# A change to a kernel

A Trainium2 kernel in raw Bass. Each change is traced through the code before it is run; then its result is given, and at the end why.

## The inputs

The reference program's inputs, by name, type and shape:

~~~text
x: float32 [8, 128, 128, 128]
L0_conv_f: float32 [12]
L1_conv_a1: float32 [1, 128, 64, 2]
L1_conv_b1: float32 [64, 128, 32, 2]
L1_conv_c1: float32 [32, 64, 32, 2]
L1_conv_d1: float32 [32, 64, 1, 2]
L1_conv_a2: float32 [1, 128, 64, 2]
L1_conv_b2: float32 [64, 128, 32, 2]
L1_conv_c2: float32 [32, 64, 32, 2]
L1_conv_d2: float32 [32, 64, 1, 2]
~~~

## The kernel

This version passes the check below. Parts that the changes do not touch are left out, as marked.

~~~python
from contextlib import ExitStack
import concourse.bass as bass
from concourse import mybir
F32 = mybir.dt.float32
F16 = mybir.dt.float16
AX = mybir.AxisListType
ALU = mybir.AluOpType
ACT = mybir.ActivationFunctionType
B, C, H, W = 8, 128, 128, 128
TAPS = 12
UPS = 2 * H + TAPS - 2
TAIL = UPS - 2 * 128
IMGS = 4
QUADS = C // IMGS
NQ = B * QUADS
# ... lines 16 to 19 left out
TR = IMGS * TAIL
# ... lines 21 to 24 left out
X_SCALE = 128.0
UNITS6 = 16
HALF = 4
SLOTS = 2 * HALF
UNIT_PAIR = (0, 1, 2) * 5 + (1,)
AUX = 3
YQ = 16
APP1_AT, OUT_AT, APP0_AT = (3, 3, 5, 5), (7, 7, 9, 9), (11, 11, 14, 14)
ON_PE = bass.OrderedEngineSet([mybir.EngineType.PE])
# ... lines 34 to 37 left out
def carry(eng, carried):
    eng.sem_inc(carried, 1)
def phase1(nc, x, ut_d, dt_d, dtail_d, mask_d, dfth_d, dftw_d, ones_d, x1, spec):
    with ExitStack() as ctx:
        def sb(name, shape, dt_=F32):
            return ctx.enter_context(nc.sbuf_tensor(name, shape, dt_))
        def sem(name):
            return ctx.enter_context(nc.semaphore(name))
        ring = ctx.enter_context(nc.psum_tensor("ring1", [128, 4, 2, 512], F32))
        ut = sb("ut", [128, UPS])
        dt = sb("dt", [128, LO + H - HI0])
        dtail = sb("dtail", [TR, IMGS * TLN + TLN])
        mask = sb("mask", [TR, IMGS, TAIL])
        dfth = sb("dfth", [128, 128])
        dftw = sb("dftw", [128, 2, 128])
        ones = sb("ones", [128, 128])
        xb = sb("xb", [128, SLOTS, IMGS, W])
        x1b = sb("x1b", [128, SLOTS, IMGS, W])
        g = sb("g", [128, 2, IMGS, W])
        uth = sb("uth", [128, 2, UPS], F16)
        dth = sb("dth", [128, 2, LO + H - HI0], F16)
        dtailh = sb("dtailh", [TR, 2, IMGS * TLN + TLN], F16)
        A = sb("A", [128, 2, 2, IMGS, UPS], F16)
        At = sb("At", [128, 2, 2, IMGS, TAIL], F16)
        Y = sb("Y", [128, 2, 2, IMGS, 2, UPS], F16)
        Yb = sb("Yb", [128, 2, 2, 2, IMGS, TAIL], F16)
        L = sb("L", [128, 2, 2, UPS])
        Lt = sb("Lt", [TR, UPS])
        Yf = sb("Yf", [128, IMGS, 2, UPS])
        Yt = sb("Yt", [TR, 2, 2, UPS], F16)
        Ytf = sb("Ytf", [TR, 2, UPS])
        Yc = sb("Yc", [TR, 2, 2, IMGS, TAIL], F16)
        Z = sb("Z", [128, 2, 2, 2, IMGS, H], F16)
        Zt = sb("Zt", [TR, 2, 2, H], F16)
        fm = sb("fm", [128, 6])
# ... lines 73 to 79 stand in the diff
        tot = sb("tot", [128, HALF, 2])
        sq = sb("sq", [128, HALF])
        var = sb("var", [128, HALF])
        std = sb("std", [128, HALF])
        rstd = sb("rstd", [128, 2, HALF])
        nmr = sb("nmr", [128, 2, HALF])
        st2 = sb("st2", [128, QUADS, 2, 3])
        sm2 = sb("sm2", [128, 2, QUADS, 2])
        mvx = sb("mvx", [128, 2, QUADS, IMGS])
        tt2 = sb("tt2", [128, 5])
        rs2 = sb("rs2", [128, 3])
        c_ld = sem("c_ld")
# ... lines 92 to 98 stand in the diff
        e_ah, e_al, e_at = sem("e_ah"), sem("e_al"), sem("e_at")
        e_l, e_lt = sem("e_l"), sem("e_lt")
        e_yf, e_yha, e_yhp, e_yl = sem("e_yf"), sem("e_yha"), sem("e_yhp"), sem("e_yl")
        e_ytf, e_yth, e_ytl, e_yb, e_yc = [sem(n) for n in ("e_ytf", "e_yth", "e_ytl", "e_yb", "e_yc")]
        e_zh, e_zl, e_zth, e_ztl = sem("e_zh"), sem("e_zl"), sem("e_zth"), sem("e_ztl")
        e_x1, e_g, e_p6, e_s6 = sem("e_x1"), sem("e_g"), sem("e_p6"), sem("e_s6")
        k_f, k_bn, k_sm, k_mv, k_tot, k_m2, k_var, k_sd, k_rs, k_nm = [sem(n) for n in (
            "k_f", "k_bn", "k_sm", "k_mv", "k_tot", "k_m2", "k_var", "k_sd", "k_rs", "k_nm")]
        b_bn, b_sm, b_x, b_tot, b_m2, b_dif, b_var, b_sd, b_rs, b_dc = [sem(n) for n in (
            "b_bn", "b_sm", "b_x", "b_tot", "b_m2", "b_dif", "b_var", "b_sd", "b_rs", "b_dc")]
        carried = [sem(f"carried_{n}") for n in ("pool", "dve")]
        x_v = x.rearrange("b c h w -> h (b c) w")
        ld_consts = ((ut, ut_d), (dt, dt_d), (dtail, dtail_d), (mask, mask_d), (dfth, dfth_d), (dftw, dftw_d),
                     (ones, ones_d))
        def pair_of(k, u):
            return (9 * k + u) % 4
        def steps(eng, first, body, last, drain, hinted=False):
            def loop(end):
                if hinted:
                    return nc.Fori(0, end, engines=ON_PE, hint_back_edge=True)
                return eng.Fori(0, end)
            first()
            with loop(B - 1) as b:
# ... lines 122 to 124 left out
            with loop(3) as i:
                body(4 * (B - 1) + i, lambda k: 8 * i + 3 + k, None)
# ... lines 127 to 130 left out
        def _(sp):
            def load(p, slot):
                sp.dma_start(xb[:, 2 * slot:2 * slot + 2].rearrange("p q i w -> p (q i) w"),
                             x_v[:, bass.ds(8 * p, 8), :]).then_inc(x_ld[slot], 16)
            def store(h, par):
                sp.wait_ge(e_x1, 4 * h + 4)
# ... lines 137 to 153 stand in the diff
                for dst, src in ld_consts:
                    sp.dma_start(dst[:], src).then_inc(c_ld, 16)
                load(2, 2)
                load(3, 3)
            def body(t, jq, s6):
                for i in range(4):
                    sp.wait_ge(e_x1, 8 * t + 2 + 2 * i)
# ... lines 161 to 163 left out
                if s6 is not None:
                    store_spectra(s6)
            def drain():
                store(63, 1)
# ... lines 168 to 174 stand in the diff
            def ground(q, k, half):
                if k % HALF == 0:
                    pool.wait_ge(k_nm, half + 1)
                wait(pool, p_s1, 2 * (q - 1))
                carry(pool, carried[0])
                pool.tensor_scalar(g[:, k % 2].rearrange("p i w -> p (i w)"),
                                   xb[:, k % SLOTS].rearrange("p i w -> p (i w)"),
                                   rstd[:, k // HALF % 2, k % HALF:k % HALF + 1],
                                   nmr[:, k // HALF % 2, k % HALF:k % HALF + 1],
                                   ALU.mult, ALU.add).then_inc(g_ok, 1)
            def step(q, k, half=None):
                e = k % 2
                def high(m):
                    pool.wait_ge(e_yf, 4 * q + m + 1)
                    carry(pool, carried[0])
                    pool.tensor_copy(Y[:, e, 0, m], Yf[:, m]).then_inc(e_yhp, 1)
                def low(m):
                    if m % 2:
                        pool.wait_ge(e_yha, 2 * q + m // 2 + 1)
                    else:
                        pool.wait_ge(e_yhp, 2 * q + m // 2 + 1)
                    pool.tensor_tensor(Y[:, e, 1, m], Yf[:, m], Y[:, e, 0, m], ALU.subtract).then_inc(e_yl, 1)
# ... lines 197 to 208 stand in the diff
                ground(0, 0, 0)
                ground(1, 1, 0)
                for q in range(4):
                    step(q, q, (q + 2) // HALF)
            def body(t, jq, s6):
                for k in range(8):
                    step(8 * t + 4 + k, k + 4, 2 * t + (6 + k) // HALF)
            def last():
                for k in range(4):
                    step(252 + k, k + 4, 63 if k < 2 else None)
            steps(pool, first, body, last, lambda: None)
        @block.tensor
        def _(pe):
            def pairs(out, data, const, start=False, stop=False):
                for n, (v, c) in enumerate(((0, 0), (0, 1), (1, 0))):
                    mm = pe.matmul(out, data(v), const(c), start=(start and n == 0), stop=(stop and n == 2),
                                   skip_group_check=True)
                return mm
            def up_rows(q, k, n, pr):
                for m in range(2):
                    mm = pe.matmul(ring[:, pr, m, 0:UPS], g[:, k % 2, 2 * n + m, :], ut[:], start=True, stop=True)
                mm.then_inc(p_s1, 1)
            def up_cols(k, m, pr):
                for t in range(2):
                    mm = pairs(ring[:, pr, t, 0:UPS], lambda v: A[:, k % 2, v, m, 128 * t:128 * t + 128],
                               lambda v: uth[:, v, :], start=True, stop=True)
                mm.then_inc(p_s2, 1)
            def down_rows(q, o, pr):
                for m in range(IMGS):
# ... lines 238 to 244 left out
                for wt in range(2):
                    bank = ring[:, pr, wt, :]
                    mm = pairs(bank.rearrange("p (i h) -> p i h", i=IMGS)[:, :, TL0:H],
                               lambda v: Yt[:, o, v, 128 * wt:128 * wt + 128],
                               lambda v: dtailh[:, v, 0:IMGS * TLN], stop=True)
                mm.then_inc(p_s3, 1)
            def tails(e, o, pr, up, down):
                if down:
# ... lines 253 to 256 left out
                    mm = pairs(zt[:, TL0:H], lambda v: Yc[:, o, v].rearrange("p i t -> p (i t)"),
                               lambda v: dtailh[:, v, IMGS * TLN:], stop=True)
                if up:
                    mm = pairs(ring[0:TR, pr, 1, 0:UPS], lambda v: At[:, e, v].rearrange("p i t -> p (i t)"),
                               lambda v: uth[:, v, :], start=True, stop=True)
                if up or down:
                    mm.then_inc(p_tl, 1)
            def down_cols(o, pr):
                bank = ring[:, pr, 0, :]
                for m in range(IMGS):
                    for t, (lo, hi) in enumerate(((0, LO), (HI0, W))):
                        pairs(bank[:, 128 * m + lo:128 * m + hi], lambda v: Z[:, o, v, t, m, :],
# ... lines 269 to 277 stand in the diff
                    if after is not None:
                        pe.wait_ge(e_s6, UNITS6 * after + 13)
                    up_cols(k, 0, pr[0])
                    wait(pe, e_yf, 4 * q)
                    if after is not None:
                        pe.wait_ge(e_s6, UNITS6 * after + 14)
                    up_cols(k, 1, pr[1])
                if up:
                    pe.wait_ge(e_al, 2 * q + 2)
                else:
                    pe.wait_ge(e_ytf, NQ)
                    pe.wait_ge(e_ztl, NQ - 1)
# ... lines 290 to 310 stand in the diff
                if up:
                    pe.wait_ge(e_at, q + 1)
                tails(e, o, pr[3], up, down)
                if nxt:
                    pe.wait_ge(g_ok, q + 2)
                    pe.wait_ge(e_yf, 4 * q + 1)
                    up_rows(q + 1, k + 1, 0, pr[4])
                if up:
                    pe.wait_ge(e_yf, 4 * q + 2)
                    up_cols(k, 2, pr[5])
                    if down:
                        pe.wait_ge(e_zl, q)
                    up_cols(k, 3, pr[6])
                if nxt:
                    pe.wait_ge(e_ytf, q + 1)
# ... lines 326 to 358 stand in the diff
                                  start=True, stop=True)
                        mm = pe.matmul(ring[:, pr, 1, 128 * n:128 * n + 128], G[:, 64 + s, :],
                                       dftw[:, 0 if s == 0 else 1, :], start=True, stop=True)
                    mm.then_inc(p_s6, 1)
            def first():
                pe.wait_ge(c_ld, 16 * len(ld_consts))
                pe.wait_ge(c_up, 1)
                pe.wait_ge(k_mv, 1)
                pe.matmul(ring[:, 0, 1, 400:400 + 2 * HALF], ones[:], mv[:].rearrange("p q s -> p (q s)"),
                          start=True, stop=True).then_inc(p_st, 1)
                pe.wait_ge(g_ok, 1)
# ... lines 370 to 380 stand in the diff
            def last():
                for k in range(4):
                    step(252 + k, k + 4, nxt=k < 3)
# ... lines 384 to 390 stand in the diff
        def _(act):
            def root(h):
                act.wait_ge(k_var, h + 1)
                act.activation(std[:], var[:], ACT.Sqrt).then_inc(k_sd, 1)
# ... lines 395 to 401 stand in the diff
                    act.wait_ge(p_s2, 4 * q + m + 1)
                    wait(act, e_yf, 4 * q + m - 1)
                    act.activation(L[:, m % 2], ring[:, pr[u], :, 0:UPS], ACT.Copy, scale=SLOPE).then_inc(e_l, 1)
                def high(m):
                    act.wait_ge(e_yf, 4 * q + m + 1)
                    act.activation(Y[:, e, 0, m], Yf[:, m], ACT.Copy).then_inc(e_yha, 1)
                if up:
                    sloped(0, 0)
# ... lines 410 to 415 stand in the diff
                        act.activation(Yb[:, o, :, t], Y[:, o, :, :, t, 256:UPS], ACT.Copy).then_inc(e_yb, 1)
                    act.wait_ge(p_s3, q)
                    act.activation(Z[:, o, 0].rearrange("p t i h -> p t (i h)"), ring[:, pr[2]], ACT.Copy
                                   ).then_inc(e_zh, 1)
                if up:
                    high(1)
                if up:
                    act.wait_ge(p_tl, q + 1)
                    wait(act, e_ytf, q)
                    act.activation(Lt[:], ring[0:TR, pr[3], 1, 0:UPS], ACT.Copy, scale=SLOPE).then_inc(e_lt, 1)
                if down:
                    act.wait_ge(p_tl, q + 1)
                    act.activation(Zt[:, o, 0, :], ring[0:TR, pr[3], 0, 0:H], ACT.Copy).then_inc(e_zth, 1)
                if nxt:
                    a_high(q + 1, k + 1, 0, pr[4])
# ... lines 431 to 452 stand in the diff
                    act.wait_ge(p_s6, UNITS6 * b + j + 1)
                    if j >= 2:
                        act.wait_ge(e_s6, UNITS6 * b + j - 1)
                    act.activation(psb[:, j % 2, :], ring[:, pair_of(5, 9 + j), 0, :], ACT.Copy,
                                   scale=rs2[:, 0:1]).then_inc(e_p6, 1)
            def first():
                root(0)
# ... lines 460 to 470 stand in the diff
            def last():
                for k in range(4):
                    step(252 + k, k + 4, nxt=k < 3, j5=26 + k)
            def drain():
                step(NQ, 0, up=False, nxt=False, j5=30)
                step(NQ + 1, 1, up=False, nxt=False, down=False, j5=31, batch=B - 1)
                spectra(B - 1)
            steps(act, first, body, last, drain)
        @block.vector
        def _(dve):
            def x_stats(loads, par, part):
                dve.wait_ge(x_ld[2 * par + part], 16 * loads)
                carry(dve, carried[1])
                for n in (2 * part, 2 * part + 1):
                    dve.bn_stats(st[:, n].rearrange("p v s -> p (v s)"),
                                 xb[:, par * HALF + n].rearrange("p i w -> p (i w)")).then_inc(k_bn, 1)
            def x_sums(h):
                dve.wait_ge(k_bn, 4 * h + 4)
                wait(dve, p_st, h)
                carry(dve, carried[1])
                dve.tensor_tensor(mv[:, :, 0], st[:, :, 0, 1], st[:, :, 1, 1], ALU.add)
                dve.tensor_tensor(sm[:, 0], st[:, :, :, 1], st[:, :, :, 1], ALU.mult).then_inc(k_sm, 1)
                dve.wait_ge(k_sm, 2 * h + 1)
                dve.scalar_tensor_tensor(out=sm[:, 1], in0=st[:, :, :, 2], scalar=1.0 / 256, in1=sm[:, 0],
                                         op0=ALU.mult, op1=ALU.add).then_inc(k_sm, 1)
                dve.wait_ge(k_sm, 2 * h + 2)
                dve.tensor_tensor(mv[:, :, 1], sm[:, 1, :, 0], sm[:, 1, :, 1], ALU.add).then_inc(k_mv, 1)
            def stats_copy(h, pr):
                dve.wait_ge(p_st, h + 1)
                carry(dve, carried[1])
                dve.tensor_scalar(tot[:].rearrange("p q s -> p (q s)"), ring[:, pr, 1, 400:400 + 2 * HALF], 0.5, None,
                                  ALU.mult).then_inc(k_tot, 1)
            def stats_var(h):
                dve.wait_ge(k_tot, h + 1)
                dve.tensor_tensor(sq[:], tot[:, :, 0], tot[:, :, 0], ALU.mult).then_inc(k_m2, 1)
                dve.wait_ge(k_m2, 2 * h + 1)
                dve.tensor_tensor(var[:], tot[:, :, 1], sq[:], ALU.subtract).then_inc(k_m2, 1)
                dve.wait_ge(k_m2, 2 * h + 2)
                dve.tensor_scalar(var[:], var[:], 0.0, EPS, ALU.max, ALU.add).then_inc(k_var, 1)
            def stats_out(h, par):
                dve.wait_ge(k_sd, h + 1)
                if not isinstance(h, int) or h >= 2:
                    dve.wait_ge(g_ok, 4 * (h - 1))
                dve.reciprocal(rstd[:, par, :], std[:]).then_inc(k_rs, 1)
                dve.wait_ge(k_rs, h + 1)
                dve.scalar_tensor_tensor(out=nmr[:, par, :], in0=tot[:, :, 0], scalar=-1.0, in1=rstd[:, par, :],
                                         op0=ALU.mult, op1=ALU.mult).then_inc(k_nm, 1)
            def batch_in(b):
                dve.wait_ge(b_bn, QUADS * (b + 1))
                wait(dve, p_st2, b)
                carry(dve, carried[1])
                wide = [128, QUADS, IMGS]
                dve.tensor_tensor(mvx[:, 0], st2[:, :, 0, 1:2].to_broadcast(wide), st2[:, :, 1, 1:2].to_broadcast(wide),
                                  ALU.add)
                dve.tensor_tensor(sm2[:, 0], st2[:, :, :, 1], st2[:, :, :, 1], ALU.mult).then_inc(b_sm, 1)
                dve.wait_ge(b_sm, 2 * b + 1)
                dve.scalar_tensor_tensor(out=sm2[:, 1], in0=st2[:, :, :, 2], scalar=1.0 / 256, in1=sm2[:, 0],
                                         op0=ALU.mult, op1=ALU.add).then_inc(b_sm, 1)
                dve.wait_ge(b_sm, 2 * b + 2)
                dve.tensor_tensor(mvx[:, 1], sm2[:, 1, :, 0:1].to_broadcast(wide), sm2[:, 1, :, 1:2].to_broadcast(wide),
                                  ALU.add).then_inc(b_x, 1)
            def batch_out(b, pr):
                dve.wait_ge(p_st2, b + 1)
                carry(dve, carried[1])
                dve.tensor_scalar(tt2[:, 0:2], ring[:, pr, 1, 500:502], 0.5, None, ALU.mult).then_inc(b_tot, 1)
                dve.wait_ge(b_tot, b + 1)
                dve.tensor_tensor(tt2[:, 2:3], tt2[:, 0:1], tt2[:, 0:1], ALU.mult).then_inc(b_m2, 1)
                dve.wait_ge(b_m2, b + 1)
                dve.tensor_tensor(tt2[:, 3:4], tt2[:, 1:2], tt2[:, 2:3], ALU.subtract).then_inc(b_dif, 1)
                dve.wait_ge(b_dif, b + 1)
                dve.tensor_scalar(tt2[:, 3:4], tt2[:, 3:4], 0.0, EPS, ALU.max, ALU.add).then_inc(b_var, 1)
                dve.wait_ge(b_sd, b + 1)
                dve.reciprocal(rs2[:, 0:1], tt2[:, 4:5]).then_inc(b_rs, 1)
                dve.wait_ge(b_rs, b + 1)
                dve.tensor_scalar(rs2[:, 1:2], rs2[:, 0:1], -1.0, None, ALU.mult)
                dve.scalar_tensor_tensor(out=rs2[:, 2:3], in0=tt2[:, 0:1], scalar=-float(H * W),
                                         in1=rs2[:, 0:1], op0=ALU.mult, op1=ALU.mult).then_inc(b_dc, 1)
                dve.wait_ge(b_dc, b + 1)
            def a_low(q, k, n, pr):
                dve.wait_ge(e_ah, 2 * q + n + 1)
                dve.tensor_tensor(A[:, k % 2, 1, 2 * n:2 * n + 2, :], ring[:, pr, :, 0:UPS],
                                  A[:, k % 2, 0, 2 * n:2 * n + 2, :], ALU.subtract).then_inc(e_al, 1)
            def y_tail(o, q):
                dve.wait_ge(e_ytl, q)
                wide = [TR, 2, IMGS, TAIL]
                dve.tensor_tensor(Yc[:, o], Yt[:, o, :, 256:UPS].unsqueeze(2).to_broadcast(wide),
                                  mask[:].unsqueeze(1).to_broadcast(wide), ALU.mult).then_inc(e_yc, 1)
            def step(q, k, up=True, nxt=True, down=True, rows=True, j5=None, half=None, loads=1, stored=None,
# ... lines 559 to 564 stand in the diff
                    dve.tensor_tensor(Yf[:, m], ring[:, pr[u], :, 0:UPS], L[:, m % 2], ALU.max).then_inc(e_yf, 1)
                if up:
                    yf(0, 0)
# ... lines 568 to 580 stand in the diff
                                      Z[:, o, 0].rearrange("p t i h -> p t (i h)"), ALU.subtract).then_inc(e_zl, 1)
                    dve.wait_ge(e_zth, q)
                    dve.tensor_tensor(Zt[:, o, 1, :], ring[0:TR, pr[3], 0, 0:H], Zt[:, o, 0, :],
                                      ALU.subtract).then_inc(e_ztl, 1)
                if up:
                    dve.wait_ge(e_lt, q + 1)
# ... lines 587 to 612 stand in the diff
                    if stored is not None:
                        dve.wait_ge(x1_st[stored[0]], 16 * stored[1] + 16)
# ... lines 615 to 623 stand in the diff
                    n0 = 1 if j == 0 else 0
                    if j == 0:
# ... lines 626 to 634 stand in the diff
                dve.wait_ge(c_ld, 16 * len(ld_consts))
                dve.tensor_reduce(fm[:, 0:1], ut[:], AX.X, ALU.max)
                dve.tensor_reduce(fm[:, 1:2], ut[:], AX.X, ALU.min).then_inc(k_f, 1)
# ... lines 638 to 657 left out
                x_stats(1, 0, 0)
                x_stats(1, 0, 1)
                x_sums(0)
                stats_copy(0, 0)
                stats_var(0)
                stats_out(0, 0)
                a_low(0, 0, 0, pair_of(-1, 4))
                a_low(0, 0, 1, pair_of(-1, 7))
                for q in range(4):
                    step(q, q, down=q >= 1, rows=q >= 2, j5=q - 2, half=1)
            def body(t, jq, s6):
                for k in range(8):
                    j5 = jq(k) - 1 if s6 is None else (jq(k) - 1) % QUADS
                    step(8 * t + 4 + k, k + 4, j5=j5, half=2 * t + 2 + k // HALF, loads=t + 2,
                         stored=(1 - k // HALF, t + k // HALF) if k % HALF == 1 else None, batch=s6 if k == 5 else None)
                    if k == 5 and s6 is not None:
                        spectra(s6)
            def last():
                for k in range(4):
                    step(252 + k, k + 4, nxt=k < 3, j5=26 + k, stored=(1, 31) if k == 1 else None)
            def drain():
                step(NQ, 0, up=False, nxt=False, j5=30)
                step(NQ + 1, 1, up=False, nxt=False, down=False, j5=31, batch=B - 1)
                spectra(B - 1)
# ... lines 682 to 684 left out
        def sb(name, shape, dt=F32):
            return ctx.enter_context(nc.sbuf_tensor(name, shape, dt))
# ... lines 687 to 693 left out
def factors(nc, bst_d, cst_d, dst_d, am_d, alt_d, b_hi, b_lo, w_hi, w_lo, am):
    with ExitStack() as ctx:
        def sb(name, shape, dt=F32):
            return ctx.enter_context(nc.sbuf_tensor(name, shape, dt))
        def sem(name):
            return ctx.enter_context(nc.semaphore(name))
        ps = ctx.enter_context(nc.psum_tensor("ps_w", [128, 8, 512], F32))
# ... lines 701 to 731 left out
        def _(pe):
            pe.wait_ge(f_neg, 1)
            for u in range(16):
# ... lines 735 to 738 left out
                for n in range(8):
                    mm = pe.matmul(ps[:, u % 8, 64 * n:64 * n + 64], cst[r, 8 * (u % 8) + n, :], dst[r, :],
                                   start=True, stop=True)
                mm.then_inc(f_wp, 1)
        @block.gpsimd
        def _(pool):
            pool.wait_ge(f_ext, 1)
            pool.partition_all_reduce(top[:], ext[:], 128, bass.bass_isa.ReduceOp.absmax).then_inc(f_top, 1)
        @block.scalar
        def _(act):
            act.wait_ge(f_sc, 1)
            for z in range(2):
                act.activation(b_hi[:, z], stage[:, z], ACT.Copy, scale=inv[:, 0:1]).then_inc(f_hi, 1)
        @block.vector
        def _(dve):
# ... lines 754 to 783 left out
            dve.tensor_scalar(back[:], mag[:, 0:1], mag[:, 1:2], X_SCALE, ALU.mult, ALU.mult).then_inc(k[4], 1)
# ... lines 785 to 806 left out
def modes(nc, spec, b_hi, b_lo, w_hi, w_lo, am, fd):
    with ExitStack() as ctx:
        def sb(name, shape, dt=F32):
            return ctx.enter_context(nc.sbuf_tensor(name, shape, dt))
        def sem(name):
            return ctx.enter_context(nc.semaphore(name))
        ring = ctx.enter_context(nc.psum_tensor("ring2", [128, 4, 2, 512], F32))
# ... lines 814 to 816 left out
        xin = sb("xin", [128, 2, B, 2, MODES])
        xs = sb("xs", [128, 2, MODES, 2, 2, B], F16)
        pout = sb("pout", [128, 2, 2, B, MODES])
        ft = sb("ft", [128, 2, B, 2, MODES])
# ... lines 821 to 832 left out
        carried = sem("carried2")
# ... lines 834 to 842 left out
        def _(sp):
            def load(s, z):
                sp.dma_start(xin[:, z].rearrange("p b r y -> p (b r y)"),
                             spec[bass.ds(64 * z + s, 1)].rearrange("s c b m -> (s c) (b m)")).then_inc(x_ld[z], 16)
            def store(s):
                sp.wait_ge(e_aux, first_aux(s + 1) + 8)
                for z in range(2):
                    sp.dma_start(fd[:, bass.ds(64 * z + s, 1)].rearrange("b s o m -> (s o) b m"),
# ... lines 851 to 856 left out
            with sp.Fori(1, MODES - 1) as s:
# ... lines 858 to 866 left out
        def _(pool):
            def current(s, z):
                for part, w in ((0, w_hi), (1, w_lo)):
                    pool.tensor_copy(wcur[:, z, part, :], w[:, z, bass.ds(s, 1)].rearrange("p s v y -> p (s v y)")
                                     ).then_inc(w_cur[z], 1)
            def convert(s, z):
# ... lines 873 to 876 left out
                carry(pool, carried)
# ... lines 878 to 885 left out
            with pool.Fori(1, MODES) as s:
                pool.wait_ge(p_bld, 32 * s - 16)
                carry(pool, carried)
                current(s, 0)
                pool.wait_ge(p_bld, 32 * s)
                carry(pool, carried)
# ... lines 892 to 895 left out
        def _(pe):
            def build(s, n):
# ... lines 898 to 902 left out
                elif n >= 3:
                    pe.wait_ge(e_lo, 16 * s + n - 2)
                elif n == 0 and not isinstance(s, int):
                    pe.wait_ge(e_lo, 16 * s - 3)
                elif n == 1:
                    wait(pe, e_lo, 16 * s)
                for k in range(4):
                    for part, (b, w) in enumerate(((b_hi, 0), (b_hi, 1), (b_lo, 0))):
                        for t in range(2):
                            r = slice(64 * t, 64 * t + 64)
                            mm = pe.matmul(ring[:, UNIT_PAIR[n], t, 128 * k:128 * k + 128], b[r, z, 4 * u + k, :],
                                           wcur[r, z, w, :], start=(part == 0), stop=(part == 2))
                            if k == 3 and part == 2:
                                mm.then_inc(p_bld, 1)
            def apply(s, z, j, g, bank):
# ... lines 918 to 921 left out
                for n in range(YQ):
# ... lines 923 to 926 left out
                    mm = pe.matmul(o[:, 0:16], Ml[:, z, y, :], xs[:, z, y, 0].rearrange("p r b -> p (r b)"),
                                   start=False, stop=True)
                mm.then_inc(p_aux, 1)
            def out(j, g, bank):
                pe.wait_ge(e_aux, g - 1)
                u, h = divmod(j, 2)
                for z in range(2):
                    for r in range(2):
                        mm = pe.matmul(ring[:, AUX, bank, 256 * z:256 * z + 256], am[:, z, r, C * u:C * u + C],
                                       pout[:, z, r, 4 * h:4 * h + 4, :].rearrange("p b y -> p (b y)"),
                                       start=(r == 0), stop=(r == 1))
                mm.then_inc(p_aux, 1)
# ... lines 939 to 952 left out
            with nc.Fori(1, MODES, engines=ON_PE, hint_back_edge=True) as s:
# ... lines 954 to 966 left out
        def _(act):
# ... lines 968 to 985 left out
            with act.Fori(1, MODES) as s:
# ... lines 987 to 995 left out
        def _(dve):
# ... lines 997 to 1037 left out
            with dve.Fori(2, MODES) as s:
# ... lines 1039 to 1043 left out
def phase3(nc, fd, x1, iy_d, ix_d, out):
    with ExitStack() as ctx:
        def sb(name, shape):
            return ctx.enter_context(nc.sbuf_tensor(name, shape, F32))
        def sem(name):
            return ctx.enter_context(nc.semaphore(name))
        ring = ctx.enter_context(nc.psum_tensor("ring3", [128, 8, 512], F32))
        iy = sb("iy", [128, W])
        ix = sb("ix", [128, H])
        F = sb("F", [128, 2, C, 2 * MODES])
        zb = sb("zb", [128, 2, IMGS * H])
# ... lines 1055 to 1067 left out
        def _(sp):
# ... lines 1069 to 1074 left out
            def load_x(h, e):
                for n in range(2):
                    sp.dma_start(xq[:, e, 8 * n:8 * n + 8, :],
                                 x1[:, bass.ds(16 * h + 8 * n, 8), :]).then_inc(r_ld, 16)
            def store(h, e):
                sp.wait_ge(e_o, 4 * (h + 1))
                sp.dma_start(out_v[:, bass.ds(16 * h, 16), :], xq[:, e]).then_inc(o_st[e % 2], 16)
            for e in range(2):
                sp.sem_inc(o_st[e], 16)
# ... lines 1084 to 1107 left out
        def _(pe):
            pe.wait_ge(c_ld, 32)
            def quad(q, k, first):
                if k < 64:
# ... lines 1112 to 1114 left out
                    for m in range(IMGS):
                        mm = pe.matmul(ring[:, k % 4, 128 * m:128 * m + 128], F[:, k // 32, 4 * (k % 32) + m, :],
                                       ix[:], start=True, stop=True)
                    mm.then_inc(p_z, 1)
            def final(q, k):
                pe.wait_ge(e_z, q + 1)
                wait(pe, e_o, q - 3)
                for m in range(IMGS):
                    mm = pe.matmul(ring[:, 4 + k % 4, 128 * m:128 * m + 128], zb[:, k % 2, 128 * m:128 * m + 128], iy[:],
                                   start=True, stop=True)
                mm.then_inc(p_o, 1)
# ... lines 1126 to 1161 left out
def layouts(inputs):
# ... lines 1163 to 1173 left out
    for m in range(IMGS):
        rows = slice(TAIL * m, TAIL * m + TAIL)
# ... lines 1176 to 1181 left out
    dfth = np.concatenate([cos[:, 0:65], sin[:, 1:64]], axis=1)
# ... lines 1183 to 1189 left out
    rows = (np.arange(64), np.concatenate([[0], np.arange(63, 0, -1)]))
# ... lines 1191 to 1219 left out
~~~

## The check

Each version is built for the chip and then run in the instruction-level simulator with its race detector on. The run must end, and the outputs must be finite and agree with the reference within bounds. A version can fail by a data race, a semaphore race, a deadlock, NaN or inf, wrong values, a read of memory that it has not written, or a refusal by the build. The simulator fills memory that was never written with NaN and refuses most reads of bytes that still belong to an earlier tile.

## Change 1, to the kernel above

~~~diff
--- before.py
+++ after.py
@@ -73,7 +73,7 @@
         fac = sb("fac", [128, 2])
         G = sb("G", [128, 128, C])
         psb = sb("psb", [128, 2, 512])
-        sp_out = sb("sp_out", [128, 2, 2, 4, 128])
+        sp_out = sb("sp_out", [128, 4, 2, 4, 128])
         st = sb("st", [128, HALF, 2, 3])
         sm = sb("sm", [128, 2, HALF, 2])
         mv = sb("mv", [128, HALF, 2])
@@ -92,7 +92,7 @@
         c_up = sem("c_up")
         x_ld = [sem(f"x_ld{n}") for n in range(4)]
         x1_st = [sem("x1_st0"), sem("x1_st1")]
-        sp_st = [sem("sp_st0"), sem("sp_st1")]
+        sp_st = [sem(f"sp_st{n}") for n in range(4)]
         g_ok = sem("g_ok")
         p_s1, p_s2, p_s3, p_tl, p_s4, p_s5, p_s6 = [sem(n) for n in ("p_s1", "p_s2", "p_s3", "p_tl", "p_s4", "p_s5", "p_s6")]
         p_st, p_st2 = sem("p_st"), sem("p_st2")
@@ -137,17 +137,18 @@
                 sp.dma_start(x1[:, bass.ds(16 * h, 16), :],
                              x1b[:, 4 * par:4 * par + 4].rearrange("p q i w -> p (q i) w")).then_inc(x1_st[par], 16)
             def store_spectra(b):
-                with sp.Fori(0, UNITS6 // 2) as j2:
-                    for e in range(2):
-                        j = 2 * j2 + e
+                with sp.Fori(0, UNITS6 // 4) as j4:
+                    for e in range(4):
+                        j = 4 * j4 + e
                         sp.wait_ge(e_s6, UNITS6 * b + j + 1)
                         for z in range(2):
                             sp.dma_start(spec[bass.ds(64 * z + 4 * j, 4), :, bass.ds(b, 1), :]
                                          .rearrange("s c o m -> c s (o m)"),
                                          sp_out[:, e, z]).then_inc(sp_st[e], 16)
             def first():
+                for e in range(4):
+                    sp.sem_inc(sp_st[e], 32)
                 for e in range(2):
-                    sp.sem_inc(sp_st[e], 32)
                     sp.sem_inc(x1_st[e], 16)
                 load(0, 0)
                 load(1, 1)
@@ -168,7 +169,8 @@
                 store_spectra(B - 1)
                 for e in range(2):
                     sp.wait_ge(x1_st[e], 16 * 33)
-                    sp.wait_ge(sp_st[e], 32 + 2 * 16 * B * UNITS6 // 2)
+                for e in range(4):
+                    sp.wait_ge(sp_st[e], 32 + 2 * 16 * B * UNITS6 // 4)
             steps(sp, first, body, lambda: store(62, 0), drain)
         @block.gpsimd
         def _(pool):
@@ -197,12 +199,14 @@
                 high(0)
                 low(0)
                 low(1)
+                if half is not None and k % HALF == 3:
+                    ground(q + 1, k + 1, half)
                 pool.wait_ge(e_yth, q + 1)
                 pool.tensor_tensor(Yt[:, e, 1, :], Ytf[:, e, :], Yt[:, e, 0, :], ALU.subtract).then_inc(e_ytl, 1)
                 high(2)
                 low(2)
                 low(3)
-                if half is not None:
+                if half is not None and k % HALF != 2:
                     ground(q + 2, k + 2, half)
             def first():
                 pool.wait_ge(c_ld, 16 * len(ld_consts))
@@ -269,9 +273,16 @@
                               lambda v: dth[:, v, LO * t:LO * t + hi - lo], start=(m == 0 and t == 0))
                 pairs(bank.rearrange("p (i w) -> p i w", i=IMGS)[:, :, TL0:W], lambda v: Zt[:, o, v, :],
                       lambda v: dtailh[:, v, 0:IMGS * TLN], stop=True).then_inc(p_s4, 1)
-            def step(q, k, up=True, nxt=True, down=True, rows=True, next_half=None, batch=None, after=None):
+            def step(q, k, up=True, nxt=True, down=True, rows=True, next_half=None, last_half=None, batch=None,
+                     after=None):
                 e, o = k % 2, 1 - k % 2
                 pr = [pair_of(k, u) for u in range(9)]
+                def row_transform():
+                    pe.wait_ge(e_x1, q - 1)
+                    for m in range(IMGS):
+                        mm = pe.matmul(ring[:, pr[8], 1, 128 * m:128 * m + 128], x1b[:, (k - 2) % SLOTS, m, :],
+                                       dfth[:], start=True, stop=True)
+                    mm.then_inc(p_s5, 1)
                 if up:
                     pe.wait_ge(e_al, 2 * q + 1)
                     wait(pe, e_yf, 4 * q - 1)
@@ -290,21 +301,13 @@
                 if down:
                     if after is not None:
                         pe.wait_ge(e_s6, UNITS6 * after + 15)
+                    if last_half is not None:
+                        pe.wait_ge(k_tot, last_half + 1)
                     down_rows(q, o, pr[2])
                 wait(pe, e_x1, q - 1)
                 wait(pe, e_g, q - 2)
                 if after is not None:
                     pe.wait_ge(e_s6, UNITS6 * after + 16)
-                if next_half is not None:
-                    pe.wait_ge(k_mv, next_half + 1)
-                    pe.matmul(ring[:, pr[3], 1, 400:400 + 2 * HALF], ones[:], mv[:].rearrange("p q s -> p (q s)"),
-                              start=True, stop=True).then_inc(p_st, 1)
-                if batch is not None:
-                    pe.wait_ge(b_x, batch + 1)
-                    for s in range(2):
-                        mm = pe.matmul(ring[:, pr[3], 1, 500 + s:501 + s], mvx[:, s].rearrange("p q i -> p (q i)"),
-                                       ones[:, 0:1], start=True, stop=True)
-                    mm.then_inc(p_st2, 1)
                 if down:
                     pe.wait_ge(e_yb, 2 * q)
                     pe.wait_ge(e_yc, q)
@@ -326,33 +329,43 @@
                     if down:
                         pe.wait_ge(e_ztl, q)
                     if next_half is not None:
-                        pe.wait_ge(k_tot, next_half + 1)
-                    if batch is not None:
-                        pe.wait_ge(b_tot, batch + 1)
+                        pe.wait_ge(k_mv, next_half + 1)
+                        pe.matmul(ring[:, pr[7], 1, 400:400 + 2 * HALF], ones[:],
+                                  mv[:].rearrange("p q s -> p (q s)"), start=True, stop=True).then_inc(p_st, 1)
                     up_rows(q + 1, k + 1, 1, pr[7])
                     pe.wait_ge(e_al, 2 * q + 3)
+                if batch is not None:
+                    row_transform()
                 if down:
                     pe.wait_ge(e_zl, q)
                     pe.wait_ge(e_ztl, q)
                     if not up:
                         pe.wait_ge(e_yf, 4 * NQ)
                     down_cols(o, pr[8])
-                if rows:
-                    pe.wait_ge(e_x1, q - 1)
-                    for m in range(IMGS):
-                        mm = pe.matmul(ring[:, pr[8], 1, 128 * m:128 * m + 128], x1b[:, (k - 2) % SLOTS, m, :],
-                                       dfth[:], start=True, stop=True)
-                    mm.then_inc(p_s5, 1)
+                if rows and batch is None:
+                    row_transform()
             def spectra(b, q):
-                if q is not None:
-                    pe.wait_ge(e_yf, 4 * q + 4)
-                    pe.wait_ge(e_al, 2 * q + 4)
-                    pe.wait_ge(e_x1, q)
                 pe.wait_ge(e_g, QUADS * (b + 1))
                 for j in range(UNITS6):
                     pr = pair_of(5, 9 + j)
                     if j >= 4:
                         pe.wait_ge(e_s6, UNITS6 * b + j - 3)
+                    elif j == 2:
+                        pe.wait_ge(b_tot, b + 1)
+                    elif j == 1:
+                        if q is not None:
+                            pe.wait_ge(e_al, 2 * q + 4)
+                        pe.wait_ge(b_x, b + 1)
+                        for n in range(2):
+                            mm = pe.matmul(ring[:, pair_of(5, 11), 1, 500 + n:501 + n],
+                                           mvx[:, n].rearrange("p q i -> p (q i)"), ones[:, 0:1],
+                                           start=True, stop=True)
+                        mm.then_inc(p_st2, 1)
+                    if q is not None:
+                        if j < 2:
+                            pe.wait_ge(e_yf, 4 * q + 3 + j)
+                        elif j == 3:
+                            pe.wait_ge(e_x1, q)
                     for n in range(4):
                         s = 4 * j + n
                         pe.matmul(ring[:, pr, 0, 128 * n:128 * n + 128], G[:, s, :], dftw[:, 0, :],
@@ -370,11 +383,13 @@
                 up_rows(0, 0, 0, pair_of(-1, 4))
                 up_rows(0, 0, 1, pair_of(-1, 7))
                 for q in range(4):
-                    step(q, q, down=q >= 1, rows=q >= 2, next_half=1 if q == 2 else None)
+                    step(q, q, down=q >= 1, rows=q >= 2, next_half=1 if q == 2 else None,
+                         last_half=1 if q == 3 else None)
             def body(t, jq, s6):
                 for k in range(8):
                     q = 8 * t + 4 + k
                     step(q, k + 4, next_half=2 * t + 2 + k // HALF if k % HALF == 2 else None,
+                         last_half=2 * t + 2 + k // HALF if k % HALF == 3 else None,
                          batch=s6 if k == 5 else None, after=s6 if k == 6 else None)
                     if k == 5 and s6 is not None:
                         spectra(s6, q)
@@ -384,7 +399,6 @@
             def drain():
                 step(NQ, 0, up=False, nxt=False)
                 step(NQ + 1, 1, up=False, nxt=False, down=False, batch=B - 1)
-                pe.wait_ge(b_tot, B)
                 spectra(B - 1, None)
             steps(pe, first, body, last, drain, hinted=True)
         @block.scalar
@@ -395,7 +409,7 @@
             def a_high(q, k, n, pr):
                 act.wait_ge(p_s1, 2 * q + n + 1)
                 act.activation(A[:, k % 2, 0, 2 * n:2 * n + 2, :], ring[:, pr, :, 0:UPS], ACT.Copy).then_inc(e_ah, 1)
-            def step(q, k, up=True, nxt=True, down=True, rows=True, j5=None, next_half=None, batch=None):
+            def step(q, k, up=True, nxt=True, down=True, rows=True, j5=None, last_half=None, batch=None):
                 e, o = k % 2, 1 - k % 2
                 pr = [pair_of(k, u) for u in range(9)]
                 def sloped(m, u):
@@ -410,6 +424,8 @@
                     act.wait_ge(e_al, 2 * q + 2)
                     act.activation(At[:, e], A[:, e, :, :, 256:UPS], ACT.Copy).then_inc(e_at, 1)
                     sloped(1, 1)
+                if last_half is not None:
+                    root(last_half)
                 if down:
                     act.wait_ge(e_yl, 4 * q)
                     for t in range(2):
@@ -431,22 +447,20 @@
                 if up:
                     act.wait_ge(e_ytf, q + 1)
                     act.activation(Yt[:, e, 0, :], Ytf[:, e, :], ACT.Copy).then_inc(e_yth, 1)
-                if batch is not None:
-                    act.wait_ge(b_var, batch + 1)
-                    act.activation(tt2[:, 4:5], tt2[:, 3:4], ACT.Sqrt, scale=X_SCALE ** 2).then_inc(b_sd, 1)
                 if up:
                     sloped(2, 5)
                     sloped(3, 6)
                     high(3)
                 if nxt:
                     a_high(q + 1, k + 1, 1, pr[7])
-                if next_half is not None:
-                    root(next_half)
                 if rows:
                     act.wait_ge(p_s5, q - 1)
                     act.activation(G[:, :, bass.ds(4 * j5, IMGS)],
                                    ring[:, pr[8], 1, :].rearrange("p (i s) -> p s i", i=IMGS),
                                    ACT.Copy).then_inc(e_g, 1)
+                if batch is not None:
+                    act.wait_ge(b_var, batch + 1)
+                    act.activation(tt2[:, 4:5], tt2[:, 3:4], ACT.Sqrt, scale=X_SCALE ** 2).then_inc(b_sd, 1)
             def spectra(b):
                 act.wait_ge(b_dc, b + 1)
                 for j in range(UNITS6):
@@ -460,11 +474,11 @@
                 a_high(0, 0, 0, pair_of(-1, 4))
                 a_high(0, 0, 1, pair_of(-1, 7))
                 for q in range(4):
-                    step(q, q, down=q >= 1, rows=q >= 2, j5=q - 2, next_half=1 if q == 2 else None)
+                    step(q, q, down=q >= 1, rows=q >= 2, j5=q - 2, last_half=1 if q == 3 else None)
             def body(t, jq, s6):
                 for k in range(8):
                     j5 = jq(k) - 1 if s6 is None else (jq(k) - 1) % QUADS
-                    step(8 * t + 4 + k, k + 4, j5=j5, next_half=2 * t + 2 + k // HALF if k % HALF == 2 else None,
+                    step(8 * t + 4 + k, k + 4, j5=j5, last_half=2 * t + 2 + k // HALF if k % HALF == 3 else None,
                          batch=s6 if k == 5 else None)
                     if k == 5 and s6 is not None:
                         spectra(s6)
@@ -559,6 +573,11 @@
                      batch=None):
                 e, o = k % 2, 1 - k % 2
                 pr = [pair_of(k, u) for u in range(9)]
+                def x1_stats():
+                    dve.wait_ge(e_x1, q - 1)
+                    carry(dve, carried[1])
+                    dve.bn_stats(st2[:, bass.ds(j5, 1)].rearrange("p o v s -> p (o v s)"),
+                                 x1b[:, (k - 2) % SLOTS].rearrange("p i w -> p (i w)")).then_inc(b_bn, 1)
                 def yf(m, u):
                     dve.wait_ge(e_l, 4 * q + m + 1)
                     wait(dve, e_yl, 4 * (q - 1) + m + 1)
@@ -568,13 +587,13 @@
                     yf(1, 1)
                 if down:
                     y_tail(o, q)
-                if rows:
-                    dve.wait_ge(e_x1, q - 1)
-                    carry(dve, carried[1])
-                    dve.bn_stats(st2[:, bass.ds(j5, 1)].rearrange("p o v s -> p (o v s)"),
-                                 x1b[:, (k - 2) % SLOTS].rearrange("p i w -> p (i w)")).then_inc(b_bn, 1)
-                if batch is not None:
-                    batch_in(batch)
+                sums = half is not None and k % HALF == 2
+                if sums:
+                    x_sums(half)
+                elif rows:
+                    x1_stats()
+                if half is not None and k % HALF == 3:
+                    stats_out(half, (k // HALF + 1) % 2)
                 if down:
                     dve.wait_ge(e_zh, q)
                     dve.tensor_tensor(Z[:, o, 1].rearrange("p t i h -> p t (i h)"), ring[:, pr[2]],
@@ -587,26 +606,21 @@
                     wait(dve, e_ytl, q - 1)
                     dve.tensor_tensor(Ytf[:, e, :], ring[0:TR, pr[3], 1, 0:UPS], Lt[:], ALU.max).then_inc(e_ytf, 1)
                 if nxt:
-                    if half is not None and k % HALF == 2:
-                        stats_copy(half, pr[3])
                     a_low(q + 1, k + 1, 0, pr[4])
-                if batch is not None:
-                    batch_out(batch, pr[3])
                 if up:
                     yf(2, 5)
                     yf(3, 6)
-                if half is not None:
-                    if k % HALF < 2:
-                        x_stats(loads, (k // HALF + 1) % 2, k % HALF)
-                    if k % HALF == 2:
-                        stats_var(half)
+                if batch is not None:
+                    batch_in(batch)
+                if half is not None and k % HALF < 2:
+                    x_stats(loads, (k // HALF + 1) % 2, k % HALF)
+                if sums and rows:
+                    x1_stats()
                 if nxt:
                     a_low(q + 1, k + 1, 1, pr[7])
-                if half is not None:
-                    if k % HALF == 1:
-                        x_sums(half)
-                    if k % HALF == 2:
-                        stats_out(half, (k // HALF + 1) % 2)
+                if sums:
+                    stats_copy(half, pr[7])
+                    stats_var(half)
                 if down:
                     slot = (k - 1) % SLOTS
                     dve.wait_ge(p_s4, q)
@@ -615,9 +629,11 @@
                     dve.scalar_tensor_tensor(out=x1b[:, slot].rearrange("p i w -> p (i w)"), in0=ring[:, pr[8], 0, :],
                                              scalar=fac[:, 1:2], in1=xb[:, slot].rearrange("p i w -> p (i w)"),
                                              op0=ALU.mult, op1=ALU.add).then_inc(e_x1, 1)
+                if batch is not None:
+                    batch_out(batch, pr[7])
             def spectra(b):
                 for j in range(UNITS6):
-                    dve.wait_ge(sp_st[j % 2], 32 * (8 * b + j // 2 + 1))
+                    dve.wait_ge(sp_st[j % 4], 32 * (4 * b + j // 4 + 1))
                     dve.wait_ge(e_p6, UNITS6 * b + j + 1)
                     q_ps = ring[:, pair_of(5, 9 + j), 1, :].rearrange("p (n m) -> p n m", n=4)
                     p_sb = psb[:, j % 2, :].rearrange("p (n m) -> p n m", n=4)
@@ -626,9 +642,9 @@
                         dve.tensor_scalar(sp_out[:, 0, 1, 0, :], q_ps[:, 0, :], rs2[:, 0:1], None, ALU.mult)
                         dve.tensor_copy(sp_out[:, 0, 0, 0, 1:], p_sb[:, 0, 1:])
                         dve.tensor_tensor(sp_out[:, 0, 0, 0, 0:1], p_sb[:, 0, 0:1], rs2[:, 2:3], ALU.add)
-                    dve.scalar_tensor_tensor(out=sp_out[:, j % 2, 0, n0:, :], in0=q_ps[:, n0:, :],
+                    dve.scalar_tensor_tensor(out=sp_out[:, j % 4, 0, n0:, :], in0=q_ps[:, n0:, :],
                                              scalar=rs2[:, 0:1], in1=p_sb[:, n0:, :], op0=ALU.mult, op1=ALU.add)
-                    dve.scalar_tensor_tensor(out=sp_out[:, j % 2, 1, n0:, :], in0=q_ps[:, n0:, :],
+                    dve.scalar_tensor_tensor(out=sp_out[:, j % 4, 1, n0:, :], in0=q_ps[:, n0:, :],
                                              scalar=rs2[:, 1:2], in1=p_sb[:, n0:, :], op0=ALU.mult,
                                              op1=ALU.add).then_inc(e_s6, 1)
             def first():
~~~

### Trace

1. Hunks in diff order.
   - `sp_out` goes from 2 to 4 slots and `sp_st` from 2 to 4 semaphores. SP `store_spectra` runs 4 trips of 4 slots, with new preloads and final waits.
   - Pool moves `ground` for quads 4n from the step with k%4==2 into the next step.
   - PE: `row_transform` becomes a function, run before `down_cols` in the batch step. The stats matmul moves from `pr[3]` to `pr[7]` bank 1, columns 400:408. The batch matmuls move into `spectra` at j==1. `k_tot` is awaited before the next `down_rows`.
   - ACT: `root` moves one step later, and the batch Sqrt moves after the G copy.
   - DVE: `x_sums`, `stats_copy`, `stats_var`, `stats_out`, `batch_in`, `batch_out` and the x1 statistics are reordered.

2. Space. `sp_out` grows from 8192 to 16384 bytes per partition. The large tensors are G 65536, Y 17024, xb and x1b 32768, A 8512, Yf 8512, Z 8192, L 4256, g 4096, psb 4096 and sp_out 16384. With the rest the sum is about 186,000 bytes. The Trainium skill gives about 208 KiB usable (212,992), so about 27 KB remain; tables sized by the unseen LO and TLN are small. Semaphores: about 66 of the 256 on the core, of which some are reserved, in this phase.

3. Spectra slots. DVE waits `sp_st[j % 4], 32 * (4 * b + j // 4 + 1)`. For b=0, j=0 this is 32, the preload. For j=4 it is 64: preload plus two DMAs of 16. For b=1, j=0 it is 160 = 32 + 4*32. For b=7, j=15 it is 32*32=1024, with 31 earlier uses plus the preload giving 1024. SP's final wait is 32+1024=1056, for 32 uses. Can a later slot use fill an earlier count? SP issues a use only after `e_s6`, which follows DVE's wait for the full earlier count, so no.

4. Can SP stall the spectra? In body t, SP needs `e_x1` up to 8t+8 before `store_spectra`. The batch step is q=8t+9 and DVE has raised `e_x1` to 8t+9 before its spectra. The stores can run.

5. Half statistics, h=1. `x_stats` run at q=0,1 and reach `k_bn` 8. `x_sums(1)` at q=2 waits 4*1+4=8 and `p_st` 1, so the previous matmul has read `mv`. PE waits `k_mv` 2, then writes `ring[:, pr[7], 1, 400:408]`. Who held that pair? 9k+7 follows 9k+3, the tails. PE has just waited `e_ytf, q + 1` and `e_ztl, q`, which are the last readers.

6. After it, `up_rows` writes columns 0:266 of the same bank with start. Does that harm columns 400:408? The skill's PSUM page says `first_mm` clears bits, not data, and nothing accumulates there. DVE reads after `a_low(q+1, k+1, 1)`, which waited `e_ah`, hence `p_s1` and ACT's read. No bank is shared at once.

7. The next writer of that pair is 9k+11, unit 2 of the next step, `down_rows`. PE waits `k_tot, last_half + 1`. With next_half=1 at q=2 and last_half=1 at q=3, that is `k_tot` 2, raised by `stats_copy(1)`. In the body, k=2,3 give 2t+2 and k=6,7 give 2t+3 for both. `last()` passes neither; the final body trip t=30, k=6,7 handles half 63. Closed by the wait.

8. Root and `stats_out`. At q=3 ACT runs `root(1)` after `sloped(1, 1)`, waiting `k_var` 2 from DVE's q=2. DVE's `stats_out(1, (0+1)%2=1)` waits `k_sd` 2. In the body, step k=7 gives par (1+1)%2=0 for the even half and step k=11 gives 1 for the odd one. Reuse of `rstd` waits `g_ok, 4 * (h - 1)`. `std` and `var` are protected by `k_sd` and `k_var`.

9. Ground order. Step 3 makes quads 4 and 5, step 4 makes 6, step 5 makes 7, step 6 none, step 7 makes 8 and 9. The half at body k=3 is 2t+9//4=2t+2, and q+1=8t+8 belongs to half 2t+2. At k=7 it is 2t+3 for quad 8t+12. `last` makes 254 and 255. `g` parity: `ground(q+1)` waits `p_s1` 2q, so quad q-1 has been read. PE needs `g_ok` q+2 before `up_rows(q+1)`, which matches.

10. Does that close a cycle? At step q with k%4==3: Pool needs `k_nm`, DVE needs `k_sd`, ACT needs `k_var` from step q-1, which depends on `p_st` before `up_rows(q, 1)` in PE's step q-1. Pool's `low(1)` needs ACT's `high(1)`, which depends on `p_s3`; that needs `k_tot` from step q-1 and earlier Y work. None needs `ground(q+1)`, so the chain only points backward.

11. Batch step, step k=9, pairs 1+u. `row_transform` writes pair 1 bank 1 after `e_al` 2q+3, which ended unit 4's use. Its source waits `e_x1` q-1. `down_cols` uses bank 0 while ACT may read bank 1, a separate bank.

12. Spectra pairs: j=0 pair 2, j=1 pair 3, j=2 pair 0, j=3 pair 1.
   - j=0 waits `e_yf` 4q+3, the end of unit 5.
   - j=1 waits 4q+4, the end of unit 6.
   - The batch matmuls write pair 0 bank 1 (pair_of(5,11)=0) after `e_al` 2q+4.
   - j=2 waits `b_tot` b+1.
   - j=3 waits `e_x1` q, and `e_g` was awaited at the start.
   DVE reads `pr[7]`: pair_of(9,7)=88%4=0, and in the drain pair_of(1,7)=16%4=0. The same pair.

13. Batch liveness. DVE raises `b_x` before its x1 work; PE's j=0 needs `e_g` 32(b+1), which ACT gives before its Sqrt wait on `b_var`. `batch_out` waits `p_st2`, which PE raises at j=1 and which does not wait for `b_tot`. Then `b_var`, `b_sd`, `b_dc`, ACT spectra. No cycle.

14. Drain, q=None. Pair 2 last held down_rows(NQ), ended by `e_zl` 256; pair 3 held the tails, ended by `e_ztl` 256. Pair 0 held step NQ's unit 8, ended by `e_x1` 256 (awaited as q-1) and `e_g` 255. Pair 1 is ended by `e_g` 256. `row_transform` itself takes pair 1 after step NQ's `e_yf, 4 * NQ`.

15. The x1 statistics at k%4==2 still run once: `if sums and rows`. In `last()` half is None, so `elif rows` runs. Thus `b_bn` reaches 32(b+1) in the batch step, before `batch_in`. `mvx` reuse waits `p_st2` b. The moved blocks keep their `carry` lines.

16. Forecast: no fault appears. The riskiest new access is DVE's late read of `pr[7]` bank 1 against the next `down_rows`, closed by `pe.wait_ge(k_tot, last_half + 1)`; its batch twin is closed by `b_tot` at j==2. The version should pass.

Verdict before the run: it passes the check (chance of passing: 88 in 100).

### Result

The version passed the check. It also gave the right result on a Trainium2 chip.

## Why change 1 passed

A near version failed with a data race:

~~~text
PsumBankConflict: PSUM bank conflict (core 0): Activation READ(ring1) and the earlier PE WRITE(ring1) both use PSUM bank 3, partitions 0-31, and nothing orders them: the earlier instruction is PE instruction #252 and engine Activation is only synchronized with PE instructions through #251.
Prior Instruction I-1886 :  PE Matmult wait:S[k_mv]>=2 out=[dt.float32@ring1_set+1936:[[4096, 128], [1, 8]]] in=[dt.float32@mv_set:[[8, 128], [1, 8]], dt.float32@ones_set:[[128, 128], [1, 128]]] start_tensor_calc=True stop_tensor_calc=True tile_size=(128, 128) tile_position=(0, 0)  update:S[p_st]++1
[cut]
~~~

From that version to this one (the hunks that bear on the fault; one other is left out):

~~~diff
--- before.py
+++ after.py
@@ -329,18 +329,12 @@
                     if down:
                         pe.wait_ge(e_ztl, q)
+                    if next_half is not None:
+                        pe.wait_ge(k_mv, next_half + 1)
+                        pe.matmul(ring[:, pr[7], 1, 400:400 + 2 * HALF], ones[:],
+                                  mv[:].rearrange("p q s -> p (q s)"), start=True, stop=True).then_inc(p_st, 1)
                     up_rows(q + 1, k + 1, 1, pr[7])
-                if next_half is not None:
-                    pe.wait_ge(k_mv, next_half + 1)
-                    pe.matmul(ring[:, pr[7], 1, 400:400 + 2 * HALF], ones[:], mv[:].rearrange("p q s -> p (q s)"),
-                              start=True, stop=True).then_inc(p_st, 1)
-                if nxt:
                     pe.wait_ge(e_al, 2 * q + 3)
                 if batch is not None:
                     row_transform()
-                    pe.wait_ge(b_x, batch + 1)
-                    for s in range(2):
-                        mm = pe.matmul(ring[:, pr[7], 1, 500 + s:501 + s], mvx[:, s].rearrange("p q i -> p (q i)"),
-                                       ones[:, 0:1], start=True, stop=True)
-                    mm.then_inc(p_st2, 1)
                 if down:
                     pe.wait_ge(e_zl, q)
@@ -359,9 +353,16 @@
                     elif j == 2:
                         pe.wait_ge(b_tot, b + 1)
+                    elif j == 1:
+                        if q is not None:
+                            pe.wait_ge(e_al, 2 * q + 4)
+                        pe.wait_ge(b_x, b + 1)
+                        for n in range(2):
+                            mm = pe.matmul(ring[:, pair_of(5, 11), 1, 500 + n:501 + n],
+                                           mvx[:, n].rearrange("p q i -> p (q i)"), ones[:, 0:1],
+                                           start=True, stop=True)
+                        mm.then_inc(p_st2, 1)
                     if q is not None:
                         if j < 2:
                             pe.wait_ge(e_yf, 4 * q + 3 + j)
-                        elif j == 2:
-                            pe.wait_ge(e_al, 2 * q + 4)
                         elif j == 3:
                             pe.wait_ge(e_x1, q)
~~~

The tightest place is the half-statistics matmul on `ring[:, pr[7], 1, 400:408]`, a bank that `up_rows(q + 1, k + 1, 1, pr[7])` also fills. Here the matmul is issued before `up_rows`. ACT's `a_high` waits `p_s1`, raised by the last `up_rows` matmul, and the Trainium skill says matmuls complete in program order, so that wait covers the statistics matmul too. Its eight columns survive because `up_rows` writes only 0:266 and `first_mm` clears bits, not data. DVE reads them in `stats_copy` after `a_low`, and `k_tot` holds the next `down_rows`.

The near version issues the matmul after `up_rows`. ACT is then synchronized only through PE #251 and may read the bank while #252 writes. The message fits: offset 1936 = 1024 + 512 + 400, pair 1 bank 1, bank 3, which is `pair_of(2, 7)` = 25 % 4 = 1 with `k_mv` >= 2. Disjoint columns do not help: the skill puts the conflict at bank × quadrant.

The batch matmuls had a like gap there, after `e_al` 2q+3 only; here `e_al, 2 * q + 4` precedes them, so both readers of that `pr[7]` bank are done. No run shows a failure of that pair.

The trace in hindsight. The forecast was right. Step 6 decided it: the statistics matmul comes before `up_rows`, ACT's read follows `p_s1`, and DVE's read follows `a_low`. It leaves the completion order of PE matmuls unspoken. Step 12 closes the batch twin with `e_al` 2q+4. Step 16 ranks the late DVE read against `down_rows` as riskiest; the near run failed at ACT's read instead, which step 6 had covered. Step 2 rests on the unseen LO and TLN for small tables. The pass settles the doubts over space and over cycles in steps 2, 10 and 13.

To carry over. When a small matmul is moved into a PSUM bank that another engine reads on a different matmul's semaphore, check whether it is issued before the matmul that raises that semaphore or else waits for that reader, even if the columns are disjoint.
